# A change to a kernel

A Trainium2 kernel in raw Bass. Each change is traced through the code before it is run; then its result is given, and at the end why.

## The inputs

From the reference program:

~~~python
kernel_name = 'mk_gnn_resnorm_d4_gnn_r8_561e7b'
~~~

The reference program's inputs, by name, type and shape:

~~~text
x: float32 [12500, 16]
src: int32 [412500]
dst: int32 [412500]
edge_attr_16: float32 [412500, 16]
edge_type_8: int32 [412500]
L0_gnn_edge_emb: float32 [8, 256]
L0_gnn_w_ih: float32 [48, 16]
L0_gnn_w_hh: float32 [48, 16]
L0_gnn_b_ih: float32 [48]
L0_gnn_b_hh: float32 [48]
L1_gnn_We: float32 [16, 256]
L1_gnn_be: float32 [256]
L1_gnn_bias: float32 [16]
L2_gnn_W1: float32 [8, 16, 16]
L2_gnn_root1: float32 [16, 16]
L2_gnn_b1: float32 [16]
L2_gnn_W2: float32 [8, 16, 16]
L2_gnn_root2: float32 [16, 16]
L2_gnn_b2: float32 [16]
L3_gnn_W1: float32 [64, 32]
L3_gnn_b1: float32 [64]
L3_gnn_W2: float32 [16, 64]
L3_gnn_b2: float32 [16]
~~~

## The kernel

This version passes the check below. Parts that the changes do not touch are left out, as marked.

~~~python
from contextlib import ExitStack, contextmanager
import concourse.bass as bass
import concourse.mybir as mybir
import numpy as np
F32, I32, BF16 = mybir.dt.float32, mybir.dt.int32, mybir.dt.bfloat16
F16, F8 = mybir.dt.float16, mybir.dt.float8e4
ALU = mybir.AluOpType
ACT = mybir.ActivationFunctionType
AX = mybir.AxisListType
P = 128
N_NODES = 12500
N_EDGES = 412500
D = 16
TYPES = 8
BLOCKS = -(-N_NODES // P)
# ... lines 16 to 19 left out
LOAD_GROUPS = -(-REAL_TILES // P)
# ... lines 21 to 24 left out
Q = 4
QUADS = -(-BLOCKS // Q)
C = 5
# ... lines 28 to 34 left out
NT = GROUPS + 1
BATCH = 10
BATCHES = NT // BATCH
# ... lines 38 to 42 left out
ST_SEL = HOTS * P
ST_KIND = ST_SEL + NT * P
ST_CODE = ST_KIND + NT * 8
# ... lines 46 to 52 stand in the diff
XW = D + ONES
AW = D + 1
X3W = 20
HID = 64
EPS = 1e-5
EVEN = "the count is even, and the loop goes by twos"
assert all(n * FIFTH >> 14 == n // C for n in range(TILES + C)) and (TILES + C) * FIFTH < 1 << 24
BOUNDED = "a block's range ends with the last tile, and a step or two of pads follow"
# ... lines 61 to 63 left out
    sb = lambda name, shape, dt=F32: ctx.enter_context(nc.sbuf_tensor(name, shape, dt))
    m.src_lo = sb("src_lo", [P, TILES], BF16)
    m.src_hi = sb("src_hi", [P, TILES], BF16)
    m.x = sb("x", [P, BLOCKS, XW])
    m.own48 = sb("own48", [P, BLOCKS + 2, 3, D], BF16)
    m.deg = sb("deg", [P, BLOCKS])
# ... lines 70 to 76 left out
    m.iota = sb("iota", [P, P])
    m.iota_b = sb("iota_b", [P, P], BF16)
# ... lines 79 to 84 left out
    m.zeros = sb("zeros", [P, 384])
    m.steps = sb("steps", [1, BLOCKS + 3], I32)
    m.last = sb("last", [1, BLOCKS], I32)
# ... lines 88 to 107 left out
    sb = lambda name, shape, dt=F32: ctx.enter_context(nc.sbuf_tensor(name, shape, dt))
# ... lines 109 to 123 left out
            def _(sp):
                for s in used:
                    sp.sem_clear(s)
def load_and_constants(nc, m, e, a, tables, rec, spills):
    with ExitStack() as ctx:
        sb = lambda name, shape, dt=F32: ctx.enter_context(nc.sbuf_tensor(name, shape, dt))
        pb = lambda name, shape: ctx.enter_context(nc.psum_tensor(name, shape, F32))
# ... lines 131 to 145 left out
        ends = sb("ends", [P, 2, BLOCKS])
# ... lines 147 to 162 left out
        rows_ready, cols_in_psum, cols_taken, w0_in_psum, ends_ready, ends_in_psum, span_ready, span_in_psum = (
            sem(n) for n in ("rows_ready", "cols_in_psum", "cols_taken", "w0_in_psum", "ends_ready", "ends_in_psum",
                             "span_ready", "span_in_psum"))
        dve_step = sem("dve_step0")
        n_w = [0]
        with nc.Block() as block:
            @block.sync
            def _(sp):
                ids = (a["src"], a["dst"], a["edge_type_8"])
                full = (LOAD_GROUPS - 1) * P * P
# ... lines 173 to 239 left out
            def _(act):
                act.wait_ge(zeros_made, 5)
                for out, in_ in small_loads():
                    act.dma_start(out, in_).then_inc(w_in, 16)
                def group(j):
                    act.wait_ge(cols_in_psum, j + 1)
                    field = lambda n: e.fields[:, bass.ds(j * P, P), n:n + 1].squeeze(2)
                    nc.scalar.copy(src_i[:, bass.ds(j * P, P)], ps_t[0][:, :])
                    nc.scalar.copy(field(3), ps_t[0][:, :])
                    nc.scalar.copy(field(1), ps_t[1][:, :])
                    nc.scalar.activation(field(2), ps_t[2][:, :], ACT.Copy, bias=1.0).then_inc(cols_taken, 1)
                with act.Fori(0, LOAD_GROUPS) as j:
                    group(j)
                act.wait_ge(w_in, 16 * n_w[0])
# ... lines 254 to 411 left out
def sort_pass(nc, m, e, attr, rec, stream, tail):
    with ExitStack() as ctx:
        sb = lambda n, shape, dt=F32: ctx.enter_context(nc.sbuf_tensor(f"sort_{n}", shape, dt))
        pb = lambda n, shape: ctx.enter_context(nc.psum_tensor(f"sort_{n}", shape, F32))
# ... lines 416 to 425 left out
        before = sb("before", [P, Q, C, NT])
# ... lines 427 to 436 left out
        rows_dst = sb("rows_dst", [P, NT, P + 2], F16)
        made = sb("made", [P, 2, ST_BYTES // 2], BF16)
        spill_f = sb("spill_f", [1, Q])
# ... lines 440 to 445 stand in the diff
        ps_total = ps_count[:, :, :, HALF * C * NT:HALF * C * NT + HALF * NT].rearrange("p a w (q g) -> p a w q g", q=HALF)
        ps_late_all = pb("ps_late", [P, 512])
# ... lines 448 to 461 stand in the diff
        READY = 4 + 2 * C + Q
        ROW_GROUPS = NT // 4
# ... lines 464 to 484 left out
        with nc.Block() as block:
# ... lines 486 to 575 left out
            def _(act):
# ... lines 577 to 583 left out
                def prepare(n):
# ... lines 585 to 590 left out
                    with act.Fori(i0, i1) as i:
                        for q in range(Q):
                            now = tiles(t0[q] + local(i, i0) * C, C)
# ... lines 594 to 629 left out
            def _(pe):
                mm = nc.tensor.matmul
                def count(a):
                    now = bass.ds(a & 1, 1)
                    pe.wait_ge(hot_made, a + 1)
                    pe.wait_ge(taken, a + 1)
                    for w in range(2):
# ... lines 637 to 639 left out
                        for c in range(C):
                            for later in range(c + 1, C):
                                mm(ps_before[:, now, w, :, later, :].squeeze(1), m.ones_b[:, :], one(c), start=False, stop=True,
                                   skip_group_check=True)
                            last = mm(ps_total[:, now, w, :, :].squeeze(1), m.ones_b[:, :], one(c), start=False, stop=c == C - 1,
                                      skip_group_check=True)
# ... lines 646 to 660 left out
                def turn(b, h):
                    pe.wait_ge(codes_made, b + 1)
                    for n in range(GROUPS_ALL):
                        pe.wait_ge(rows_taken, b * GROUPS_ALL + n + 1)
                        if n == 2 * ROW_GROUPS:
                            pe.wait_ge(sel_t_made, b + 1)
                        if n >= 2 * ROW_GROUPS:
                            pe.sem_inc(pe_passed, 1)
                        for k in range(4):
                            j = 4 * (n % ROW_GROUPS) + k
                            if n < 2 * ROW_GROUPS:
                                what = 1 - n // ROW_GROUPS
                                last = mm(ps_rows[:, n & 1, k, :], code[:, h, what, j:j + 1].to_broadcast([P, P]),
                                          m.ident_h[:, :], start=True, stop=True)
                            else:
# ... lines 676 to 688 stand in the diff
                v.memset(hot_all[:, :, :, :], 0.0)
                v.memset(late_wide[:, :], 0.0)
                v.memset(ring[:, :, :, :, :], 1.0).then_inc(ring_made, 1)
# ... lines 692 to 704 left out
                dve.sem_inc(taken, 2)
                dve.sem_inc(rows_taken, 2)
                dve.sem_inc(built, 2)
                def find(i, n):
                    a = i + n
                    now = bass.ds(a & 1, 1)
                    dve.wait_ge(counted, a + 1)
                    dve.wait_ge(keys_ready, a + 1)
                    shape = [P, 2, HALF * C, NT]
                    v.tensor_tensor(hot_all[:, now, :, 0:HALF * C * NT].squeeze(1).rearrange("p w (k g) -> p w k g", g=NT),
                                    keys[:, place_of(i), :, :].squeeze(1).rearrange("p (w q) c -> p w (q c)", w=2)
                                    .unsqueeze(3).to_broadcast(shape),
                                    row[:, :].unsqueeze(1).unsqueeze(1).to_broadcast(shape), ALU.is_equal).then_inc(hot_made, 1)
                def place(i, n):
                    a = i + n
                    now = bass.ds(a & 1, 1)
# ... lines 721 to 736 left out
                    v.tensor_tensor(base[:, :, :].rearrange("p (w q) g -> p w q g", w=2),
                                    base[:, :, :].rearrange("p (w q) g -> p w q g", w=2),
                                    ps_total[:, now, :, :, :].squeeze(1), ALU.add).then_inc(taken, 1)
# ... lines 740 to 768 left out
                    dve.sem_inc(dve_passed, 1)
# ... lines 770 to 773 left out
                def one_quad(n):
# ... lines 775 to 777 left out
                    v.tensor_scalar(row[:, :], m.iota[:, 0:NT], row_first[:, bass.ds(n, 1)], None, ALU.add)\
                        .then_inc(base_made, 1)
                    dve.wait_ge(base_made, n + 1)
                    find(i0, n)
                    with dve.Fori(i0, i1) as i:
# ... lines 783 to 789 stand in the diff
                    v.tensor_scalar(code[:, h, 1, :], recb[:, h, :, D + 2:D + 3].squeeze(2), m.minus_first[:, bass.ds(b, 1)],
                                    None, ALU.add).then_inc(codes_made, 1)
                    dve.wait_ge(stored, b * 32 + 32)
                    dve.sem_inc(dve_passed, 1)
                    v.tensor_copy(made[:, h, ST_CODE // 2:ST_SELT // 2].bitcast(F32), recb[:, h, :, D + 1:D + 2].squeeze(2))
                    v.tensor_tensor(now[:, ST_KIND:ST_CODE].rearrange("p (j t) -> p j t", t=TYPES),
                                    m.iota[:, 1:1 + TYPES].unsqueeze(1).to_broadcast([P, NT, TYPES]),
                                    recb[:, h, :, D + 3:D + 4].to_broadcast([P, NT, TYPES]), ALU.is_equal, saturate=False)
                    dve.wait_ge(rows_taken, b * GROUPS_ALL + ROW_GROUPS + 2)
                    dve.sem_inc(dve_passed, 1)
                    sel_t = now[:, ST_SELT:ST_SELT + NT * P].rearrange("p (j n) -> p j n", n=P)
                    for js in (slice(0, NT - 1), slice(NT - 1, NT)):
                        last = v.tensor_scalar(sel_t[:, js, :], rows_dst[:, js, 0:P], m.node[:, 0:1], None, ALU.is_equal,
                                               saturate=False)
                    last.then_inc(sel_t_made, 1)
                    hot3 = now[:, 0:GROUPS * SPREAD * P].rearrange("p (j k n) -> p j k n", k=SPREAD, n=P)
                    for w in range(3):
                        js = slice(w * THIRD, (w + 1) * THIRD)
                        dve.wait_ge(rows_taken, b * GROUPS_ALL + ROW_GROUPS + ((w + 1) * THIRD + 3) // 4 + 2)
                        dve.sem_inc(dve_passed, 1)
                        for k in range(SPREAD):
                            v.tensor_scalar(hot3[:, js, k, :], rows_code[:, js, :], m.code_of[:, k:k + 1], None, ALU.is_equal,
                                            saturate=False)
                    v.tensor_scalar(now[:, (HOTS - 1) * P:HOTS * P], rows_code[:, SELF, :], m.code_of[:, 0:1], None,
                                    ALU.is_equal, saturate=False).then_inc(codes_used, 1)
# ... lines 815 to 820 stand in the diff
                    for q in range(Q):
                        build(n * Q + q, q & 1)
                i0, i1 = all_steps(dve)
                with dve.Fori(i0, i1) as i:
# ... lines 825 to 841 left out
                v.tensor_tensor(spill_sum[1][:, 1:Q], spill_sum[0][:, 1:Q], spill_sum[0][:, 0:Q - 1], ALU.add).then_inc(base_made, 1)
                dve.wait_ge(base_made, QUADS + 5)
                v.tensor_copy(spill_sum[0][:, 0:2], spill_sum[1][:, 0:2])
# ... lines 845 to 850 stand in the diff
        sb = lambda n, shape, dt=F32: ctx.enter_context(nc.sbuf_tensor(f"{name}_{n}", shape, dt))
        pb = lambda n, shape: ctx.enter_context(nc.psum_tensor(f"{name}_{n}", shape, F32))
        sem = ctx.enter_context(stage_semaphores(nc, name))
# ... lines 854 to 856 left out
        outer = sb("outer", [P, cols])
# ... lines 858 to 865 left out
        src_ready, turned, same_made, outer_made, sums_ready, place_made, out_ready, step, passed = (
            sem(n) for n in ("src_ready", "turned", "same_made", "outer_made", "sums_ready", "place_made", "out_ready",
                             "step", "passed"))
        rec_in, landed, added = (m.dma_sem(f"{name}_{n}") for n in ("rec_in", "landed", "added"))
# ... lines 870 to 873 left out
        with nc.Block() as block:
            @block.sync
            def _(sp):
                n = count(sp)
                for q in range(Q):
                    with sp.Fori(n[q], n[q + 1]) as i:
                        sp.wait_ge(out_ready, i + 1)
                        sp.sem_inc(passed, 1)
                        at = nc.s_assert_within((i - n[q]) * P + SLOTS, 0, TRASH, skip_runtime_bounds_check_because=BOUNDED)
                        sp.dma_start(recs[:, :], rec[q][bass.ds(at, P), :]).then_inc(rec_in, 16)
            @block.gpsimd
            def _(pool):
                n = total(pool)
                with pool.Fori(0, n) as i:
                    pool.wait_ge(src_ready, i + 1)
                    pool.sem_inc(passed, 1)
                    nc.gpsimd.indirect_dma_start(
                        out=xg[:, :], out_offset=None, in_=table,
                        in_offset=bass.IndirectOffsetOnAxis(ap=src[:, 0:1], axis=0)).then_inc(landed, 16)
                    pool.wait_ge(out_ready, i + 2)
                    pool.wait_ge(added, i * 16)
                    pool.sem_inc(passed, 1)
                    nc.gpsimd.indirect_dma_start(
                        out=sums, out_offset=bass.IndirectOffsetOnAxis(ap=out_idx[:, 0:1], axis=0),
                        in_=out_rows[:, :], in_offset=None, compute_op=ALU.add).then_inc(added, 16)
                pool.wait_ge(added, n * 16)
            @block.tensor
            def _(pe):
                n = total(pe)
                with pe.Fori(0, n) as i:
                    pe.wait_ge(rec_in, i * 16 + 16)
                    nc.tensor.transpose(rows_d[:, :], recs[:, D + 2:D + 3].to_broadcast([P, P]), m.ident[:, :])\
                        .then_inc(turned, 1)
                    pe.wait_ge(same_made, i + 1)
                    pe.wait_ge(outer_made, i + 1)
                    nc.tensor.matmul(summed[:, :], same[:, :], outer[:, :], start=True, stop=True).then_inc(sums_ready, 1)
            @block.scalar
            def _(act):
                n = total(act)
                with act.Fori(0, n) as i:
                    act.wait_ge(sums_ready, i + 1)
                    act.wait_ge(added, i * 16)
                    act.wait_ge(place_made, i + 1)
                    nc.scalar.copy(out_idx[:, :], place[:, :])
                    nc.scalar.copy(out_rows[:, :], summed[:, :]).then_inc(out_ready, 1)
            @block.vector
            def _(dve):
# ... lines 921 to 924 left out
                with dve.Fori(0, n) as i:
                    dve.wait_ge(rec_in, i * 16 + 16)
                    v.tensor_copy(src[:, :], recs[:, D + 4:D + 5]).then_inc(src_ready, 1)
                    if not by_attr:
                        v.tensor_scalar(outer[:, cols - TYPES:cols], m.iota[:, 1:1 + TYPES], recs[:, D + 3:D + 4], None,
                                        ALU.is_equal).then_inc(step, 1)
# ... lines 931 to 944 left out
                    kinds = recs[:, 0:AW] if by_attr else outer[:, cols - TYPES:cols]
                    v.tensor_tensor(outer[:, 0:wide * D].rearrange("p (w f) -> p w f", f=D),
                                    kinds.unsqueeze(2).to_broadcast([P, wide, D]),
                                    xg[:, :].unsqueeze(1).to_broadcast([P, wide, D]), ALU.mult).then_inc(outer_made, 1)
def kind_pass(nc, m, name, stream, spilled, layer, by_count=None, count=False, weights=(), width=D):
# ... lines 950 to 957 stand in the diff
        sem = ctx.enter_context(stage_semaphores(nc, name))
        chunks_in = [BATCH * SPREAD] * (BATCHES - 1) + [HOTS - (BATCHES - 1) * BATCH * SPREAD]
        hot = [sb(f"hot{q}", [P, chunks_in[q] * P // 2], BF16) for q in range(BATCHES)]
        sel = [sb(f"sel{q}", [P, BATCH * P // 2], BF16) for q in range(BATCHES)]
        kind = [sb(f"kind{q}", [P, BATCH * TYPES // 2], BF16) for q in range(BATCHES)]
        extra = [sb(f"extra{h}", [P, sums_w + TYPES]) for h in range(2)]
        feats = [sb(f"feats{n}", [P, BATCH, 3, D], BF16) for n in range(2)]
        masks = [sb(f"masks{n}", [P, BATCH, TYPES, D], BF16) for n in range(2)]
        full = [sb(f"full{n}", [P, BATCH, cols_all], BF16) for n in range(2)]
# ... lines 967 to 988 stand in the diff
        with nc.Block() as block:
            @block.sync
            def _(sp):
                def load_hot(b, q):
                    at, n = q * BATCH * SPREAD * P // 2, chunks_in[q] * P // 2
                    sp.dma_start(hot[q][:, :], stream[bass.ds(b, 1), :, at:at + n].squeeze(0)).then_inc(hot_in[q], 16)
                def load_sel(b, q):
                    at, n = (ST_SEL + q * BATCH * P) // 2, BATCH * P // 2
# ... lines 997 to 1002 left out
                def next_block(b, b2, h):
                    for q in range(BATCHES):
                        sp.wait_ge(gathered, b * BATCHES + q + 1)
                        sp.sem_inc(passed, 1)
                        load_hot(b2, q)
                        sp.wait_ge(expanded, b * BATCHES + q + 3)
                        sp.sem_inc(passed, 1)
                        load_kind(b2, q)
                        sp.wait_ge(added, b * BATCHES + q + 3)
                        sp.sem_inc(passed, 1)
                        load_sel(b2, q)
                        if q == 0 and h is not None:
                            sp.wait_ge(finished, b + 2)
                            sp.sem_inc(passed, 1)
# ... lines 1017 to 1022 left out
                with nc.Fori(0, BLOCKS - 2, 2, engines=[sp.engine], hint_back_edge=True) as pair:
                    b = nc.s_assert_within(pair, 0, BLOCKS - 4, skip_runtime_bounds_check_because=EVEN)
# ... lines 1025 to 1027 left out
                last = BLOCKS - 1
                for q in range(2):
                    sp.wait_ge(gathered, last * BATCHES + q + 1)
# ... lines 1031 to 1052 stand in the diff
                def gather(b, q, h):
                    now = hots(hot[q])
                    pe.wait_ge(taken, b * BATCHES + q + 1)
                    if q == BATCHES - 1:
                        pe.wait_ge(rows_ready, b + 1)
                    pe.wait_ge(hot_in[q], b * 16 + 16)
                    pe.sem_inc(pe_passed, 1)
                    for n in range(BATCH):
                        j = q * BATCH + n
# ... lines 1062 to 1067 left out
                    last.then_inc(gathered, 1)
                def scatter(b, q, h):
                    now = hots(sel[q])
                    pe.wait_ge(expanded, b * BATCHES + q + 3)
                    pe.wait_ge(sel_in[q], b * 16 + 16)
                    if q == 0:
                        pe.wait_ge(finished, b + 1)
                    pe.sem_inc(pe_passed, 1)
# ... lines 1076 to 1079 left out
                    last.then_inc(added, 1)
                def turn(b):
                    pe.wait_ge(own_made, b + 1)
                    for n, (c, w) in enumerate(chunks):
                        last = nc.tensor.transpose(acc_t[0:w, n, :], own[:, c:c + w], m.ident[:, :])
                    last.then_inc(own_turned, 1)
                def multiply(b):
                    pe.wait_ge(turned_out, b + 1)
# ... lines 1088 to 1103 stand in the diff
                    b = nc.s_assert_within(pair, 0, BLOCKS - 2, skip_runtime_bounds_check_because=EVEN)
                    for h in range(2):
                        gather(b + h, 2, h)
                        scatter(b + h, 0, h)
                        turn(b + h)
                        gather(b + h, 3, h)
                        scatter(b + h, 1, h)
# ... lines 1111 to 1123 stand in the diff
                    kinds = hots(kind[q]).rearrange("p (j t) -> p j t", t=TYPES)
                    act.wait_ge(expanded, b * BATCHES + q + 1)
                    act.wait_ge(kind_in[q], b * 16 + 16)
                    act.sem_inc(act_passed, 1)
                    nc.scalar.copy(masks[q & 1][:, :, :, :], kinds.unsqueeze(3).to_broadcast([P, BATCH, TYPES, D]))
                    act.wait_ge(gathered, b * BATCHES + q + 1)
                    nc.scalar.copy(feats[q & 1][:, :, :, :].rearrange("p j k f -> p (j k f)"), got[q & 1][:, 0:BATCH * 3 * D])\
                        .then_inc(taken, 1)
                def turned(b):
                    act.wait_ge(own_turned, b + 1)
                    for n, (c, w) in enumerate(chunks):
                        last = nc.scalar.copy(own_t[0:w, n, :], acc_t[0:w, n, :])
                    last.then_inc(turned_out, 1)
                def keep(b):
                    act.wait_ge(multiplied, b + 1)
                    nc.scalar.copy(m.r_all[:, bass.ds(b, 1), 0:width].squeeze(1), res[:, :])
                nc.scalar.copy(own_rows[:, 0, :, :], m.own48[:, 0, :, :]).then_inc(rows_ready, 1)
                act.sem_inc(expanded, 2)
                take(0, 0, 0)
                with nc.Fori(0, BLOCKS, 2, engines=[act.engine], hint_back_edge=True) as pair:
                    b = nc.s_assert_within(pair, 0, BLOCKS - 2, skip_runtime_bounds_check_because=EVEN)
                    for h in range(2):
                        take(b + h, 1, h)
                        nc.scalar.copy(own_rows[:, 1 - h, :, :], m.own48[:, bass.ds(b + (h + 1), 1), :, :].squeeze(1))\
                            .then_inc(rows_ready, 1)
# ... lines 1149 to 1154 left out
                keep(BLOCKS)
            @block.vector
            def _(dve):
# ... lines 1158 to 1174 stand in the diff
                    by_kind = sums.rearrange("p (t f) -> p t f", f=D)
                    dve.wait_ge(own_turned, b + 1)
                    v.tensor_copy(own[:, sums_w:sums_w + XW], m.x[:, at, :].squeeze(1))
                    dve.wait_ge(added, b * BATCHES + BATCHES + 2)
                    v.tensor_reduce(by_kind, acc[h][:, 0:cols].rearrange("p (t k f) -> p t f k", k=3, f=D), AX.X, ALU.add)\
# ... lines 1180 to 1186 left out
                    if by_count is not None:
                        v.tensor_tensor(by_kind, by_kind, by_count[:, at, :].squeeze(1).unsqueeze(2).to_broadcast([P, TYPES, D]),
                                        ALU.mult).then_inc(own_made, 1)
                    else:
                        dve.sem_inc(own_made, 1)
                    dve.sem_inc(finished, 1)
                dve.sem_inc(finished, 2)
                v.memset(own[:, :], 0.0).then_inc(own_made, 1)
                dve.wait_ge(own_made, 1)
                expand(0, 0, 0)
                with nc.Fori(0, BLOCKS, 2, engines=[dve.engine], hint_back_edge=True) as pair:
                    b = nc.s_assert_within(pair, 0, BLOCKS - 2, skip_runtime_bounds_check_because=EVEN)
                    for h in range(2):
                        for q in range(1, BATCHES):
# ... lines 1201 to 1212 stand in the diff
        sem = ctx.enter_context(stage_semaphores(nc, name))
        st = [sb(f"st{h}", [P, ST_SEL // 2], BF16) for h in range(2)]
        recb = [sb(f"recb{h}", [P, NT, RW]) for h in range(2)]
        extra = [sb(f"extra{h}", [P, cols]) for h in range(2)]
        dst_lo = [sb(f"dst_lo{h}", [P, NT]) for h in range(2)]
        feats = [sb(f"feats{n}", [P, BATCH, D]) for n in range(2)]
        sel = [sb(f"sel{n}", [P, BATCH, P]) for n in range(2)]
        outer = [sb(f"outer{n}", [P, BATCH, cols]) for n in range(2)]
# ... lines 1221 to 1225 left out
        src_hi, src_lo = sb("src_hi", [P, 2, share]), sb("src_lo", [P, 2, share])
# ... lines 1227 to 1230 left out
        hist = pb("hist", [P, 512])[:, 0:BLOCKS]
        st_in = [m.dma_sem(f"{name}_st_in{h}") for h in range(2)]
        extra_in = [m.dma_sem(f"{name}_extra_in{h}") for h in range(2)]
        (gathered, taken, expanded, added, finished, own_made, own_turned, turned_out, multiplied, lo_made, passed,
         rows_ready, pe_passed, hist_made, hist_summed, src_taken, pool_passed, away_made) = (
            sem(n) for n in ("gathered", "taken", "expanded", "added", "finished", "own_made", "own_turned", "turned_out",
# ... lines 1237 to 1241 left out
        with nc.Block() as block:
            @block.sync
            def _(sp):
# ... lines 1245 to 1254 left out
                with nc.Fori(0, QUADS - 1, engines=[sp.engine], hint_back_edge=True) as n:
                    b = n * Q
                    for k in range(Q):
                        sp.wait_ge(added, (b + k) * BATCHES + BATCHES + 2)
# ... lines 1259 to 1266 left out
            def _(pool):
                g = nc.gpsimd
                with nc.Fori(0, BLOCKS, 2, engines=[pool.engine], hint_back_edge=True) as pair:
                    b = nc.s_assert_within(pair, 0, BLOCKS - 2, skip_runtime_bounds_check_because=EVEN)
                    for h in range(2):
                        now = bass.ds((b + h) * share + first_tile, share)
                        pool.wait_ge(hist_made, b + h + 1)
                        g.tensor_copy(src_hi[:, h, :], m.src_hi[:, now]).then_inc(src_taken, 1)
                        g.tensor_copy(src_lo[:, h, :], m.src_lo[:, now]).then_inc(src_taken, 1)
            @block.tensor
            def _(pe):
                mm = nc.tensor.matmul
                def histogram(b, h):
                    pe.wait_ge(hist_made, b + 3)
                    for n in range(share):
                        last = mm(hist[:, :], ends1[h][:, n, BLOCKS:], ends1[h][:, n, 0:BLOCKS], start=False, stop=False,
                                  skip_group_check=True)
                    last.then_inc(hist_summed, 1)
                def gather(b, q, h):
                    now = hots(h)
# ... lines 1287 to 1340 left out
                mm(hist[:, :], m.zeros[:, 0:P], m.zeros[:, 0:BLOCKS], start=False, stop=True,
                   skip_group_check=True).then_inc(multiplied, 1)
# ... lines 1343 to 1374 left out
            def _(dve):
# ... lines 1376 to 1379 left out
                def expand(b, q, h):
                    js = slice(q * BATCH, (q + 1) * BATCH)
                    shape = [P, BATCH, AW, D]
# ... lines 1383 to 1422 left out
        step = sem("step")
        with nc.Block() as block:
            @block.vector
            def _(dve):
                v = nc.vector
                x = m.x[:, :, 0:D]
                if first:
                    v.memset(m.x3[:, :, :], 0.0)
                    v.memset(m.own48[:, BLOCKS:BLOCKS + 2, :, :], 0.0)
                v.tensor_copy(m.own48[:, 0:BLOCKS, 0, :], x).then_inc(step, 1)
                dve.wait_ge(step, 1)
                v.tensor_tensor(rest[:, :, :], x, m.own48[:, 0:BLOCKS, 0, :], ALU.subtract).then_inc(step, 1)
                v.tensor_tensor(m.own48[:, 0:BLOCKS, 1, :], x, m.own48[:, 0:BLOCKS, 0, :], ALU.subtract).then_inc(step, 1)
                dve.wait_ge(step, 3)
                v.tensor_tensor(m.own48[:, 0:BLOCKS, 2, :], rest[:, :, :], m.own48[:, 0:BLOCKS, 1, :], ALU.subtract).then_inc(step, 1)
                dve.wait_ge(step, 4)
def node_pass(nc, m, name, body, table_out=None):
    with ExitStack() as ctx:
        sb = lambda n, shape, dt=F32: ctx.enter_context(nc.sbuf_tensor(f"{name}_{n}", shape, dt))
# ... lines 1442 to 1444 left out
        step, to_act, from_act, x_ready = (sem(n) for n in ("step", "to_act", "from_act", "x_ready"))
# ... lines 1446 to 1474 left out
            def _(act):
                for n, (func, out, in_) in enumerate(asked):
                    act.wait_ge(to_act, n + 1)
                    nc.scalar.activation(out, in_, func).then_inc(from_act, 1)
            @block.sync
            def _(sp):
                if table_out is not None:
                    sp.wait_ge(x_ready, 1)
                    sp.dma_start(table_out.rearrange("(b p) f -> p b f", p=P), m.x[:, :, 0:D]).then_inc(x_out, 16)
                    sp.wait_ge(x_out, 16)
# ... lines 1485 to 1488 left out
        def _(dve):
            nc.vector.tensor_copy(m.x3[:, :, 0:D], m.x[:, :, 0:D])
            nc.vector.tensor_scalar(keep[:, :, :], m.r[:, :, 0:D], 0.0, None, ALU.max).then_inc(h_ready, 1)
            dve.wait_ge(h_ready, 1)
            nc.vector.tensor_copy(m.x[:, :, 0:D], keep[:, :, :]).then_inc(h_ready, 1)
        @block.sync
        def _(sp):
            sp.wait_ge(h_ready, 2)
            sp.dma_start(table_out.rearrange("(b p) f -> p b f", p=P), m.x[:, :, 0:D]).then_inc(h_out, 16)
            sp.wait_ge(h_out, 16)
# ... lines 1499 to 1501 left out
        step, to_act, from_act = (sem(n) for n in ("step", "to_act", "from_act"))
# ... lines 1503 to 1506 left out
            def _(dve):
                v = nc.vector
                v.tensor_reduce(t[:, :], m.cnt[:, :, :], AX.X, ALU.add).then_inc(step, 1)
                dve.wait_ge(step, 1)
                v.tensor_tensor(t[:, :], t[:, :], m.deg[:, :], ALU.add).then_inc(step, 1)
                dve.wait_ge(step, 2)
                v.tensor_scalar(t[:, :], t[:, :], 1e-5, None, ALU.max).then_inc(to_act, 1)
                dve.wait_ge(from_act, 1)
                v.reciprocal(m.deg[:, :], m.deg[:, :]).then_inc(step, 1)
                dve.wait_ge(step, 3)
                v.tensor_copy(m.x3[:, :, D:D + 1].squeeze(2), m.deg[:, :])
                v.tensor_copy(m.x3[:, :, 0:D], m.x[:, :, 0:D]).then_inc(step, 1)
            @block.scalar
            def _(act):
                act.wait_ge(to_act, 1)
                nc.scalar.activation(m.deg[:, :], t[:, :], ACT.Sqrt).then_inc(from_act, 1)
            @block.sync
            def _(sp):
                sp.wait_ge(step, 4)
                sp.dma_start(table3.rearrange("(b p) f -> p b f", p=P), m.x3[:, :, :]).then_inc(out_done, 16)
                sp.wait_ge(out_done, 16)
def spill_sheaf_pass(nc, m, rec, table, sums):
    with ExitStack() as ctx:
        sb = lambda n, shape, dt=F32: ctx.enter_context(nc.sbuf_tensor(f"x4_{n}", shape, dt))
        pb = lambda n, shape: ctx.enter_context(nc.psum_tensor(f"x4_{n}", shape, F32))
        sem = ctx.enter_context(stage_semaphores(nc, "x4"))
        recs = sb("recs", [P, RW])
        ends = sb("ends", [P, 2])
# ... lines 1535 to 1559 left out
        ones_made, ids_ready, idx_ready, turned, x_ready, hid_in_psum, hid_ready, v_ready, same_made, msg_made, sums_ready, \
            place_made, out_ready, step, passed = (
                sem(n) for n in ("ones_made", "ids_ready", "idx_ready", "turned", "x_ready", "hid_in_psum", "hid_ready", "v_ready",
                                 "same_made", "msg_made", "sums_ready", "place_made", "out_ready", "step", "passed"))
        rec_in, landed, added = (m.dma_sem(f"x4_{n}") for n in ("rec_in", "landed", "added"))
# ... lines 1565 to 1567 left out
        with nc.Block() as block:
            @block.sync
            def _(sp):
                n = [0] + [sp.value_load(m.spill[0:1, k:k + 1], min_val=1, max_val=TILES * Q) for k in range(1, Q + 1)]
                for k in range(Q):
                    with nc.Fori(n[k], n[k + 1], engines=[sp.engine], hint_back_edge=True) as i:
                        sp.wait_ge(out_ready, i + 1)
                        sp.sem_inc(passed, 1)
                        at = nc.s_assert_within((i - n[k]) * P + SLOTS, 0, TRASH, skip_runtime_bounds_check_because=BOUNDED)
                        sp.dma_start(recs[:, :], rec[k][bass.ds(at, P), :]).then_inc(rec_in, 16)
            @block.gpsimd
            def _(pool):
                n = total(pool)
                with nc.Fori(0, n, engines=[pool.engine], hint_back_edge=True) as i:
                    pool.wait_ge(idx_ready, i + 1)
                    pool.sem_inc(passed, 1)
                    for k in range(2):
                        nc.gpsimd.indirect_dma_start(
                            out=xg[:, k, :], out_offset=None, in_=table,
                            in_offset=bass.IndirectOffsetOnAxis(ap=idx[:, k:k + 1], axis=0)).then_inc(landed, 16)
                    pool.wait_ge(out_ready, i + 2)
                    pool.wait_ge(added, i * 32)
                    pool.sem_inc(passed, 1)
                    for k in range(2):
                        nc.gpsimd.indirect_dma_start(
                            out=sums[k], out_offset=bass.IndirectOffsetOnAxis(ap=out_idx[:, k:k + 1], axis=0),
                            in_=out_rows[:, k, :], in_offset=None, compute_op=ALU.add).then_inc(added, 16)
                pool.wait_ge(added, n * 32)
            @block.tensor
            def _(pe):
                mm, tr = nc.tensor.matmul, nc.tensor.transpose
# ... lines 1599 to 1618 left out
            def _(act):
                n = total(act)
                act.wait_ge(ones_made, 1)
                with nc.Fori(0, n, engines=[act.engine], hint_back_edge=True) as i:
                    act.wait_ge(turned, i + 1)
                    nc.scalar.copy(x_t[0:D, :, :], ps_x[0:D, 0:2, :]).then_inc(x_ready, 1)
                    act.wait_ge(hid_in_psum, i + 1)
                    nc.scalar.activation(hid[:, :], ps_h, ACT.Relu).then_inc(hid_ready, 1)
                    act.wait_ge(sums_ready, i + 1)
                    act.wait_ge(added, i * 32)
                    act.wait_ge(place_made, i + 1)
                    nc.scalar.copy(out_idx[:, :], place[:, :])
                    nc.scalar.copy(out_rows[:, :, :], summed).then_inc(out_ready, 1)
# ... lines 1632 to 1682 left out
def slot_sheaf_pass(nc, m, stream, tail):
# ... lines 1684 to 1687 left out
    NS = NT // SUB
    SET = (0, 1, 2, 0, 1)
    with ExitStack() as ctx:
        sb = lambda n, shape, dt=F32: ctx.enter_context(nc.sbuf_tensor(f"sheaf_{n}", shape, dt))
        pb = lambda n, shape: ctx.enter_context(nc.psum_tensor(f"sheaf_{n}", shape, F32))
# ... lines 1693 to 1748 left out
        with nc.Block() as block:
# ... lines 1750 to 1863 left out
            def _(pe):
                mm = nc.tensor.matmul
                def turn(s_all, s):
                    q, first = s >> 1, (s & 1) * SUB
                    now, own_side = hots(gather[q]), side[s // (NS // 2)]
# ... lines 1869 to 2093 left out
            def _(sp):
                for k in range(2):
                    sp.dma_start(part[k][:, :, :], sums[k][0:NODE_PAD, :].rearrange("(b p) f -> p b f", p=P))\
                        .then_inc(part_in, 16)
                sp.wait_ge(part_in, 32)
# ... lines 2099 to 2110 left out
            def _(sp):
                whole = (BLOCKS - 1) * P
                sp.dma_start(out[0:whole, :].rearrange("(b p) f -> p b f", p=P), m.x[:, 0:BLOCKS - 1, 0:D])\
                    .then_inc(y_done, 16)
                sp.dma_start(out[whole:N_NODES, :], m.x[0:LAST_NODES, BLOCKS - 1, 0:D]).then_inc(y_done, 16)
                sp.wait_ge(y_done, 32)
# ... lines 2117 to 2119 left out
        feats = m.x[:, :, 0:D]
# ... lines 2121 to 2134 left out
        y, feats = tmp[0][:, :, :], m.x[:, :, 0:D]
# ... lines 2136 to 2210 left out
~~~

## The check

Each version is built for the chip and then run in the instruction-level simulator with its race detector on. The run must end, and the outputs must be finite and agree with the reference within bounds. A version can fail by a data race, a semaphore race, a deadlock, NaN or inf, wrong values, a read of memory that it has not written, or a refusal by the build. The simulator fills memory that was never written with NaN and refuses most reads of bytes that still belong to an earlier tile.

## Change 1, to the kernel above

~~~diff
--- before.py
+++ after.py
@@ -46,7 +46,8 @@
 ST_SELT = ST_CODE + NT * 4
 ST_BYTES = ST_SELT + NT * P
 NOWHERE = 1000000.0
-SHARES = (5, 18, 5, 5)
+ATTR_SHARE = 18
+SORT_SHARE = 15
 LOCAL = 4095
 T_BIG = 4096.0
 ONES = 2
@@ -440,6 +441,11 @@
         spill_i = sb("spill_i", [1, Q], I32)
         spill_sum = [sb(f"spill_sum{k}", [1, Q]) for k in range(2)]
         zero_rec = sb("zero_rec", [P, RW])
+        ends_room = m.own48.rearrange("p b k f -> p (b k f)").bitcast(F8)
+        lo1 = [ends_room[:, h * SORT_SHARE * P:(h + 1) * SORT_SHARE * P].rearrange("p (t n) -> p t n", n=P) for h in range(2)]
+        hi_at = 2 * SORT_SHARE * P
+        hi1 = [ends_room[:, hi_at + h * SORT_SHARE * BLOCKS:hi_at + (h + 1) * SORT_SHARE * BLOCKS]
+               .rearrange("p (t n) -> p t n", n=BLOCKS) for h in range(2)]
         HALF = Q // 2
         ps_count = pb("ps_count", [P, 2, 2, 512])
         ps_before = ps_count[:, :, :, 0:HALF * C * NT].rearrange("p a w (q c g) -> p a w q c g", q=HALF, c=C)
@@ -448,14 +454,16 @@
         ps_late = ps_late_all[:, 0:Q * C].rearrange("p (q c) -> p q c", q=Q)
         ps_late_total = ps_late_all[:, Q * C:Q * C + Q]
         ps_rows = pb("ps_rows", [P, 2, 4, P])
+        ps_hist = pb("ps_hist", [P, 512])
+        hist, numbers = ps_hist[:, 0:BLOCKS], ps_hist[:, P:2 * P]
         (keys_ready, fields_ready, idx_ready, scattered, hot_made, counted, taken, late_made, late_counted, step,
          rows_ready, rows_taken, codes_made, built, passed, sp_passed, base_made, ring_made, spill_made,
-         dve_passed, pe_passed, act_passed, sel_t_made, codes_used) = (
+         dve_passed, pe_passed, act_passed, sel_t_made, codes_used, numbers_made, ends_made, ends_summed, hist_done) = (
             sem(n) for n in (
                 "keys_ready", "fields_ready", "idx_ready", "scattered", "hot_made", "counted", "taken", "late_made",
                 "late_counted", "step", "rows_ready", "rows_taken", "codes_made", "built", "passed", "sp_passed",
                 "base_made", "ring_made", "spill_made", "dve_passed", "pe_passed",
-                "act_passed", "sel_t_made", "codes_used"))
+                "act_passed", "sel_t_made", "codes_used", "numbers_made", "ends_made", "ends_summed", "hist_done"))
         landed = [m.dma_sem(f"sort_landed{k}") for k in range(2)]
         attr_in, rec_in, stored, wiped = (m.dma_sem(f"sort_{n}") for n in ("attr_in", "rec_in", "stored", "wiped"))
         LINKS = 14
@@ -676,13 +684,24 @@
                                 last = mm(ps_rows[:, n & 1, k, :], hots(h)[:, ST_SELT + j * P:ST_SELT + (j + 1) * P],
                                           m.ident_b[:, :], start=True, stop=True)
                         last.then_inc(rows_ready, 1)
+                def count_sources(b, h):
+                    pe.wait_ge(ends_made, b + 1)
+                    for n in range(SORT_SHARE):
+                        last = mm(hist, lo1[h][:, n, :], hi1[h][:, n, :], start=False, stop=False, skip_group_check=True)
+                    last.then_inc(ends_summed, 1)
+                mm(hist, m.zeros[:, 0:P], m.zeros[:, 0:BLOCKS], start=True, stop=False, skip_group_check=True)
+                pe.sem_inc(ends_summed, 2)
                 one_quad(0)
                 with pe.Fori(0, QUADS - 1) as n:
                     one_quad(n + 1)
                     for q in range(Q):
                         turn(n * Q + q, q & 1)
+                        count_sources(n * Q + q, q & 1)
                 for b in range((QUADS - 1) * Q, BLOCKS):
                     turn(b, b & 1)
+                    count_sources(b, b & 1)
+                mm(hist, m.zeros[:, 0:P], m.zeros[:, 0:BLOCKS], start=False, stop=True, skip_group_check=True)\
+                    .then_inc(hist_done, 1)
             @block.vector
             def _(dve):
                 v = nc.vector
@@ -783,7 +802,16 @@
                         find(i + 1, n)
                         place(i, n)
                     dve.sem_inc(taken, 1)
+                def split_sources(b, h):
+                    now = bass.ds(b * SORT_SHARE + ATTR_SHARE * BLOCKS, SORT_SHARE)
+                    dve.wait_ge(ends_summed, b + 1)
+                    for out, ends, w in ((hi1, m.src_hi, BLOCKS), (lo1, m.src_lo, P)):
+                        shape = [P, SORT_SHARE, w]
+                        last = v.tensor_tensor(out[h][:, :, :], ends[:, now].unsqueeze(2).to_broadcast(shape),
+                                               numbers[:, 0:w].unsqueeze(1).to_broadcast(shape), ALU.is_equal, saturate=False)
+                    last.then_inc(ends_made, 1)
                 def build(b, h):
+                    split_sources(b, h)
                     now = hots(h)
                     dve.wait_ge(rec_in, b * 16 + 16)
                     v.tensor_copy(code[:, h, 0, :], recb[:, h, :, D + 1:D + 2].squeeze(2))
@@ -815,6 +843,8 @@
                     dve.wait_ge(sel_t_made, b + 1)
                     dve.wait_ge(codes_used, b + 1)
                     dve.sem_inc(built, 1)
+                v.tensor_copy(numbers, m.iota[:, :]).then_inc(numbers_made, 1)
+                dve.wait_ge(numbers_made, 1)
                 one_quad(0)
                 with dve.Fori(0, QUADS - 1) as n:
                     one_quad(n + 1)
@@ -845,6 +875,8 @@
                 v.tensor_tensor(spill_sum[0][:, 2:Q], spill_sum[1][:, 2:Q], spill_sum[1][:, 0:Q - 2], ALU.add).then_inc(base_made, 1)
                 dve.wait_ge(base_made, QUADS + 6)
                 v.tensor_copy(m.spill[:, 1:Q + 1], spill_sum[0][:, :])
+                dve.wait_ge(hist_done, 1)
+                v.tensor_tensor(m.deg[:, :], m.deg[:, :], hist, ALU.add)
 def spill_pass(nc, m, name, rec, table, sums, wide, by_attr):
     cols = wide * D + (0 if by_attr else TYPES)
     with ExitStack() as ctx:
@@ -950,8 +982,6 @@
     cols = TYPES * 3 * D
     cols_all = cols + (TYPES if count else 0)
     sums_w = TYPES * D
-    share = SHARES[layer]
-    first_tile = sum(SHARES[:layer]) * BLOCKS
     with ExitStack() as ctx:
         sb = lambda n, shape, dt=F32: ctx.enter_context(nc.sbuf_tensor(f"{name}_{n}", shape, dt))
         pb = lambda n, shape: ctx.enter_context(nc.psum_tensor(f"{name}_{n}", shape, F32))
@@ -967,22 +997,18 @@
         own = sb("own", [P, sums_w + XW])
         own_t = sb("own_t", [P, 2, P])
         own_rows = sb("own_rows", [P, 2, 3, D], BF16)
-        hi1 = [sb(f"hi1{h}", [P, share, BLOCKS], BF16) for h in range(2)]
-        lo1 = [sb(f"lo1{h}", [P, share, P], BF16) for h in range(2)]
-        src_hi, src_lo = sb("src_hi", [P, 2, share]), sb("src_lo", [P, 2, share])
         acc = [pb(f"acc{h}", [P, 512]) for h in range(2)]
         got = [pb(f"got{n}", [P, 512]) for n in range(2)]
         acc_t = pb("acc_t", [P, 4, P])
         res = pb("res", [P, 512])[:, 0:width]
-        hist = pb("hist", [P, 512])[:, 0:BLOCKS]
         hot_in = [m.dma_sem(f"{name}_hot_in{q}") for q in range(BATCHES)]
         sel_in = [m.dma_sem(f"{name}_sel_in{q}") for q in range(BATCHES)]
         kind_in = [m.dma_sem(f"{name}_kind_in{q}") for q in range(BATCHES)]
         extra_in = [m.dma_sem(f"{name}_extra_in{h}") for h in range(2)]
-        (gathered, taken, expanded, added, finished, own_made, own_turned, turned_out, multiplied, hist_made, hist_summed,
-         step, passed, src_taken, rows_ready, pe_passed, dve_passed, act_passed) = (
+        (gathered, taken, expanded, added, finished, own_made, own_turned, turned_out, multiplied,
+         step, passed, rows_ready, pe_passed, dve_passed, act_passed) = (
             sem(n) for n in ("gathered", "taken", "expanded", "added", "finished", "own_made", "own_turned", "turned_out",
-                             "multiplied", "hist_made", "hist_summed", "step", "passed", "src_taken", "rows_ready", "pe_passed", "dve_passed", "act_passed"))
+                             "multiplied", "step", "passed", "rows_ready", "pe_passed", "dve_passed", "act_passed"))
         chunks = ((0, sums_w), (sums_w, XW))
         def hots(tile):
             return tile[:, :].bitcast(F8)
@@ -1031,22 +1057,6 @@
                     load_hot(0, q)
                 sp.wait_ge(expanded, last * BATCHES + 3)
                 load_kind(0, 0)
-            @block.gpsimd
-            def _(pool):
-                g = nc.gpsimd
-                with nc.Fori(0, BLOCKS, 2, engines=[pool.engine], hint_back_edge=True) as pair:
-                    b = nc.s_assert_within(pair, 0, BLOCKS - 2, skip_runtime_bounds_check_because=EVEN)
-                    for h in range(2):
-                        now = bass.ds((b + h) * share + first_tile, share)
-                        pool.wait_ge(hist_summed, b + h + 1)
-                        g.tensor_copy(src_hi[:, h, :], m.src_hi[:, now]).then_inc(src_taken, 1)
-                        g.tensor_copy(src_lo[:, h, :], m.src_lo[:, now]).then_inc(src_taken, 1)
-                        pool.wait_ge(src_taken, (b + h) * 2 + 2)
-                        pool.sem_inc(passed, 1)
-                        for n in range(share):
-                            g.tensor_scalar(hi1[h][:, n, :], m.iota_b[:, 0:BLOCKS], src_hi[:, h, n:n + 1], None, ALU.is_equal)
-                            last = g.tensor_scalar(lo1[h][:, n, :], m.iota_b[:, :], src_lo[:, h, n:n + 1], None, ALU.is_equal)
-                        last.then_inc(hist_made, 1)
             @block.tensor
             def _(pe):
                 mm = nc.tensor.matmul
@@ -1088,16 +1098,8 @@
                     for n, (c, w) in enumerate(chunks):
                         last = mm(res[:, :], own_t[0:w, n, :], weights[n], start=n == 0, stop=n == len(chunks) - 1)
                     last.then_inc(multiplied, 1)
-                def histogram(b, h):
-                    pe.wait_ge(hist_made, b + 1)
-                    for n in range(share):
-                        last = mm(hist[:, :], lo1[h][:, n, :], hi1[h][:, n, :], start=False, stop=False,
-                                  skip_group_check=True)
-                    last.then_inc(hist_summed, 1)
-                pe.sem_inc(hist_summed, 2)
                 pe.sem_inc(added, 2)
                 pe.sem_inc(taken, 2)
-                mm(hist[:, :], m.zeros[:, 0:P], m.zeros[:, 0:BLOCKS], start=True, stop=False, skip_group_check=True)
                 gather(0, 0, 0)
                 gather(0, 1, 0)
                 with nc.Fori(0, BLOCKS, 2, engines=[pe.engine], hint_back_edge=True) as pair:
@@ -1111,13 +1113,10 @@
                         gather(b + h + 1, 0, 1 - h)
                         multiply(b + h)
                         scatter(b + h, 2, h)
-                        histogram(b + h, h)
                         gather(b + h + 1, 1, 1 - h)
                         scatter(b + h, 3, h)
                 turn(BLOCKS)
                 multiply(BLOCKS)
-                mm(hist[:, :], m.zeros[:, 0:P], m.zeros[:, 0:BLOCKS], start=False, stop=True,
-                   skip_group_check=True).then_inc(multiplied, 1)
             @block.scalar
             def _(act):
                 def take(b, q, h):
@@ -1158,17 +1157,15 @@
                 v = nc.vector
                 def expand(b, q, h):
                     kinds = hots(kind[q]).rearrange("p (j t) -> p j t", t=TYPES)
-                    shape = [P, BATCH, TYPES, D]
+                    shape = [P, BATCH, TYPES, 3, D]
                     dve.wait_ge(taken, b * BATCHES + q + 3)
                     dve.wait_ge(added, b * BATCHES + q + 1)
                     dve.sem_inc(dve_passed, 1)
                     if count:
                         v.tensor_copy(full[q & 1][:, :, cols:cols_all], kinds)
-                    for k in range(3):
-                        last = v.tensor_tensor(full[q & 1][:, :, 0:cols].rearrange("p j (t k f) -> p j t k f", t=TYPES, k=3)[:, :, :, k, :],
-                                               feats[q & 1][:, :, k:k + 1, :].to_broadcast(shape),
-                                               masks[q & 1][:, :, :, :], ALU.mult)
-                    last.then_inc(expanded, 1)
+                    v.tensor_tensor(full[q & 1][:, :, 0:cols].rearrange("p j (t k f) -> p j t k f", t=TYPES, k=3),
+                                    feats[q & 1][:, :, :, :].unsqueeze(2).to_broadcast(shape),
+                                    masks[q & 1][:, :, :, :].unsqueeze(3).to_broadcast(shape), ALU.mult).then_inc(expanded, 1)
                 def finish(b, h, b2):
                     at = bass.ds(b, 1)
                     sums = own[:, 0:sums_w]
@@ -1201,12 +1198,10 @@
                             expand(b + h, q, h)
                         expand(b + h + 1, 0, 1 - h)
                         finish(b + h, h, b)
-                dve.wait_ge(multiplied, BLOCKS + 2)
-                v.tensor_tensor(m.deg[:, :], m.deg[:, :], hist[:, :], ALU.add)
 def attr_pass(nc, m, name, stream, rec, spilled, weights):
     cols = AW * D
-    share = SHARES[1]
-    first_tile = SHARES[0] * BLOCKS
+    share = ATTR_SHARE
+    first_tile = 0
     with ExitStack() as ctx:
         sb = lambda n, shape, dt=F32: ctx.enter_context(nc.sbuf_tensor(f"{name}_{n}", shape, dt))
         pb = lambda n, shape: ctx.enter_context(nc.psum_tensor(f"{name}_{n}", shape, F32))
~~~

### Trace

1. The hunks, in order.
   - Constants: `SHARES` becomes `ATTR_SHARE = 18` and `SORT_SHARE = 15`.
   - `sort_pass` buffers: `lo1` and `hi1` become F8 views of `m.own48`. A new PSUM tensor `ps_hist` is cut into `hist` (columns 0:98) and `numbers` (columns 128:256). Four semaphores are added: `numbers_made`, `ends_made`, `ends_summed`, `hist_done`.
   - TensorE: a zeroing matmul, `sem_inc(ends_summed, 2)`, `count_sources` after each `turn`, and a closing matmul that raises `hist_done`.
   - VectorE: `split_sources` at the head of `build`, a copy of `m.iota` into `numbers`, and at the end `m.deg += hist`.
   - `kind_pass`: the histogram goes from GpSimd, TensorE and VectorE, with its buffers and semaphores. `expand` becomes one five-dimensional multiply in place of three.
   - `attr_pass`: share 18, first tile 0.

2. Does every tile get counted once? `BLOCKS` is ceil(12500/128) = 98. The old shares add to 33 per block, and 18 + 15 = 33. The attr pass covers tiles 0 to 1763. The sort covers `b * 15 + 1764`: block 0 starts at 1764, block 50 at 2514, and block 97 at 3219, ending at 3234 = 33 × 98. The old split ended at the same place, and 412500/128 needs 3223 tiles. The totals agree.

3. Do the views fit in `own48`? It holds 100 × 3 × 16 = 4800 bf16 elements, or 9600 bytes per partition. `lo1` takes 2 × 15 × 128 = 3840 bytes and `hi1` takes 2 × 15 × 98 = 2940, so 6780 in all. The split function later writes `own48[:, 0:BLOCKS, 0..2]`, and its `first` call clears the two extra blocks. The line that places that call relative to the sort is left out. `lo1` and `hi1` are written by `split_sources` before `count_sources` reads them, because `ends_made >= b + 1` stands between.

4. PSUM space: `ps_count` is 2 × 2 × 2 KiB per partition, four banks; `ps_late` is one; `ps_rows` is 2 × 4 × 128 fp32, two banks. The printed tensors make seven, and `ps_hist` is the eighth of eight. That fits exactly as printed.

5. Operands of `split_sources`: one bf16 SBUF source, one fp32 PSUM source, and an F8 SBUF output. The Trainium skill's PSUM page allows a VectorE instruction one tensor input from PSUM, and this has one. Numbers 0 to 127 are exact in bf16. The copy into `numbers` writes fp32, a legal PSUM width, and `dve.wait_ge(numbers_made, 1)` orders it before its reads. The matmuls take F8 on both sides.

6. The new `expand` has shape [P, 10, 8, 3, 16]. The output's t, k, f run contiguously (48, 16, 1), so it needs at most two free dims. `feats` reduces to j, t with step 0, and a 48-long run: three. `masks` reduces to (j t) of 80 with step 16, k with step 0, and f: three. Each operand can be expressed in three free dims, which suits the three 3-D patterns of the instruction. Whether the builder merges them is not shown, so a small chance of refusal stays. The product is the same as the three former slices, and `expanded` still rises once per call.

7. Semaphore counts for `ends_summed`. It starts at 2. `split_sources(0)` wants 1 and `split_sources(1)` wants 2; both go at once. `split_sources(2)` wants 3, which `count_sources(0)` brings. `split_sources(50)` wants 51, after count 48. `split_sources(97)` wants 98, after count 95. Halves alternate by `b & 1`, so reuse of `lo1[h]`, `hi1[h]` waits for the reader. TensorE's `count_sources(b)` wants `ends_made >= b + 1`, issued before the rest of `build(b)`. `turn(b)` precedes `count_sources(b)` and needs `build(b)` and ScalarE's `rows_taken`, neither of which waits for count b. No cycle appears.

8. The bank: are TensorE's writes of `hist` and VectorE's reads of `numbers` kept apart? They are different columns, 0:98 and 128:256, of the same 2 KiB bank on all 128 partitions. The Trainium skill's PSUM page says that two engines on one bank and quadrant at once raise `PSUM_COLLISION`, disjoint columns included, and asks for semaphores by bank. By step 7, `split_sources(b)` is held only until count b − 2 has finished. Count b − 1 is therefore the one to test.

9. Take b = 1. VectorE ends `build(0)` with waits on `sel_t_made` and `codes_used`, raised by its own instructions, then starts `split_sources(1)`: `dve.wait_ge(ends_summed, 2)` has been met since the beginning. TensorE is in `turn(0)`; from `n == 2 * ROW_GROUPS` it waits for `sel_t_made >= 1`, then does the last ten groups and enters `count_sources(0)` on `ends_made >= 1`, met long ago. Nothing printed makes `split_sources(1)` wait for `count_sources(0)`, or the reverse. Fifteen matmuls write the bank while VectorE reads about 15 × 98 and 15 × 128 elements from it.

10. Does some other wait close it? Inside `build(b)` the `rows_taken` waits come after `split_sources(b)`, so they order nothing before it. At b = 4, `one_quad` stands between, and its `counted` wait may order count 3 before split 4, since TensorE runs in order. At b = 1, 2, 3, 5 and so on no such call intervenes. For b = 50 the wait proves count 48 only, and count 49 is open; at b = 97 count 96 is open.

11. The start has a second such pair. TensorE's `mm(hist, m.zeros..., start=True, ...)` and VectorE's `v.tensor_copy(numbers, m.iota[:, :])` both touch the bank before either engine's `one_quad(0)`, and neither waits on the other in the printed lines: `numbers_made` is awaited by VectorE alone. The zeroing clears written bits, not data, so `numbers` keeps its values; the two accesses are nevertheless unordered.

12. The ending: `hist_done` follows the last matmul on TensorE, and VectorE waits for it before `m.deg += hist`; that read is ordered. In `kind_pass`, the removed waits on `hist_summed`, `src_taken` and `multiplied >= BLOCKS + 2` guarded only the removed buffers and the `hist` read. `keep(BLOCKS)` still awaits `multiplied` at `BLOCKS + 1`, which `multiply(BLOCKS)` raises.

13. Weighing: counts, space and values hold. The faults are the unordered same-bank accesses of steps 9 and 11, met first at the start and then in most blocks, byte-disjoint but bank-shared. A refusal over the five-dimensional multiply would come sooner but is less likely. The forecast is a race report for the PSUM bank of `ps_hist`; a detector judging bytes alone would let it pass.

Verdict before the run: it fails with a data race (chance of passing: 32 in 100).

### Result

The version failed with a data race.

~~~text
PsumBankConflict: PSUM bank conflict (core 0): DVE WRITE(sort_ps_hist) and the earlier PE WRITE(sort_ps_hist) both use PSUM bank 7, partitions 0-31, and nothing orders them: the earlier instruction is PE instruction #85 and engine DVE is only synchronized with PE instructions through #84.
Prior Instruction I-3099 :  PE Matmult out=[dt.float32@sort_ps_hist_set:[[512, 128], [1, 98]]] in=[dt.float32@zeros_set:[[384, 128], [1, 98]], dt.float32@zeros_set:[[384, 128], [1, 128]]] start_tensor_calc=True stop_tensor_calc=False tile_size=(128, 128) tile_position=(0, 0) 
Current Instruction I-5248 : DVE TensorCopy out=[dt.float32@sort_ps_hist_set+128:[[512, 128], [1, 128]]] in=[dt.float32@iota_set:[[128, 128], [1, 128]]]  update:S[sort_numbers_made]++1
~~~

## Trying a fix

Step 11 found this pair, step 9 its repeats: PE #85, I-3099, zeroes `hist`; DVE, synchronized through #84, copies `iota` into `numbers` (I-5248), also bank 7. The repair must keep DVE off that bank until `hist_done`; reading `m.iota` from SBUF mends all three places.

~~~diff
--- before.py
+++ after.py
@@ -456,13 +456,13 @@
         ps_rows = pb("ps_rows", [P, 2, 4, P])
         ps_hist = pb("ps_hist", [P, 512])
-        hist, numbers = ps_hist[:, 0:BLOCKS], ps_hist[:, P:2 * P]
+        hist = ps_hist[:, 0:BLOCKS]
         (keys_ready, fields_ready, idx_ready, scattered, hot_made, counted, taken, late_made, late_counted, step,
          rows_ready, rows_taken, codes_made, built, passed, sp_passed, base_made, ring_made, spill_made,
-         dve_passed, pe_passed, act_passed, sel_t_made, codes_used, numbers_made, ends_made, ends_summed, hist_done) = (
+         dve_passed, pe_passed, act_passed, sel_t_made, codes_used, ends_made, ends_summed, hist_done) = (
             sem(n) for n in (
                 "keys_ready", "fields_ready", "idx_ready", "scattered", "hot_made", "counted", "taken", "late_made",
                 "late_counted", "step", "rows_ready", "rows_taken", "codes_made", "built", "passed", "sp_passed",
                 "base_made", "ring_made", "spill_made", "dve_passed", "pe_passed",
-                "act_passed", "sel_t_made", "codes_used", "numbers_made", "ends_made", "ends_summed", "hist_done"))
+                "act_passed", "sel_t_made", "codes_used", "ends_made", "ends_summed", "hist_done"))
         landed = [m.dma_sem(f"sort_landed{k}") for k in range(2)]
         attr_in, rec_in, stored, wiped = (m.dma_sem(f"sort_{n}") for n in ("attr_in", "rec_in", "stored", "wiped"))
@@ -809,5 +809,5 @@
                         shape = [P, SORT_SHARE, w]
                         last = v.tensor_tensor(out[h][:, :, :], ends[:, now].unsqueeze(2).to_broadcast(shape),
-                                               numbers[:, 0:w].unsqueeze(1).to_broadcast(shape), ALU.is_equal, saturate=False)
+                                               m.iota[:, 0:w].unsqueeze(1).to_broadcast(shape), ALU.is_equal, saturate=False)
                     last.then_inc(ends_made, 1)
                 def build(b, h):
@@ -844,6 +844,4 @@
                     dve.wait_ge(codes_used, b + 1)
                     dve.sem_inc(built, 1)
-                v.tensor_copy(numbers, m.iota[:, :]).then_inc(numbers_made, 1)
-                dve.wait_ge(numbers_made, 1)
                 one_quad(0)
                 with dve.Fori(0, QUADS - 1) as n:
~~~

Only TensorE now touches the `ps_hist` bank until `hist_done`, which orders the single VectorE read. `m.iota` has the same values and dtype as the copy, is already read by `one_quad`, and starts on the same partition as the source ids, so no new quadrant mix arises. No memory is added. The remaining risk is a hidden fault in the `own48` views, since some other uses of `own48` are left out, or in the counts; both look sound as printed. Chance of passing: 84 in 100.

The patched version passed the check.

The run confirms that moving the table's reads to `m.iota` clears the report, and with them gone no later fault showed; the patched version was not run on a chip. It cures the fault and adds no wait. The histogram stays in the sort. What it gives up is the PSUM operand: both comparisons now take two SBUF inputs. The plan's "must keep DVE off that bank until `hist_done`" was stricter than the rule: waits that order each VectorE access against TensorE's matmuls would also do. No other bank was free by step 4's count.

## Why change 1 failed

The Trainium skill's PSUM page decides it: two engines may not use one bank and quadrant at once, and disjoint columns do not help. Before the change the sort had no `ps_hist`, and `kind_pass` kept `hist` in a tensor of its own, which VectorE read only after `dve.wait_ge(multiplied, BLOCKS + 2)`.

The result on a chip can be harmed: by the same page such an overlap raises `PSUM_COLLISION`, and a VectorE write that collides is mostly dropped. Whether this pair overlaps in time was not measured.

The trace in hindsight. Step 11 decided it, with the rule quoted in step 8, and step 4's count of seven banks before `ps_hist` fits the bank in the message. The result settles step 13's doubt over a detector that looks at bytes alone: this one judges by bank. The passing run of the patched version, which keeps the five-dimensional multiply of step 6, settles that the build accepts it. Step 9's pair, `split_sources(1)` reading `numbers` beside `count_sources(0)`, was not reached by the message, and the patched version does not have it. Step 3's order of the split function rested on left-out lines, as did step 9's "last ten groups"; the passing run shows no fault in the `own48` views.

To carry over. When a change puts a constant or scratch area in spare columns of a PSUM bank that TensorE accumulates into, check that waits order every access by the other engine against each of those matmuls in the same partition quadrants, the zeroing one included; disjoint columns do not separate them.
